# Rebalance of the attention phase: second-norm statistics joined on GpSimd, router-logit copy on ScalarE, first-expert weight split moved later

A Trainium2 kernel in raw Bass, reviewed for correctness before it was run.

## The reference

~~~python
import numpy as np
import jax
import jax.numpy as jnp
def _softmax(x, axis=-1):
    return jax.nn.softmax(x, axis=axis)
def _gelu(x):
    return jax.nn.gelu(x, approximate=True)
def _silu(x):
    return jax.nn.silu(x)
def _sigmoid(x):
    return jax.nn.sigmoid(x)
def _layernorm(x, axis=-1, eps=1e-05):
    m = jnp.mean(x, axis=axis, keepdims=True)
    v = jnp.var(x, axis=axis, keepdims=True)
    return (x - m) / jnp.sqrt(v + eps)
def _scatter_add(tgt, idx, src, axis=0):
    return tgt.at[idx].add(src)
def _segment_sum(src, seg, n):
    return jax.ops.segment_sum(src, seg, n)
kernel_name = 'mk_flamingo_gated_d1_seqx_r4_15c073'
def setup_inputs(seed: int=0):
    np.random.seed(seed)
    _w = jnp.asarray
    def _rec_inputs():
        import jax
        import jax.numpy as jnp
        _rk = jax.random.key(seed)
        x = -0.0003929 + 0.9999 * jax.random.normal(jax.random.fold_in(_rk, 1), (4, 1024, 256), jnp.float32)
        _lenS = 1024 - jax.random.randint(jax.random.fold_in(_rk, 7), (4,), 0, max(1, 1024 // 4) + 1, jnp.int32)
        _lenS2 = 77 - jax.random.randint(jax.random.fold_in(_rk, 8), (4,), 0, max(1, 77 // 4) + 1, jnp.int32)
        _ctx_1024P = jax.random.normal(jax.random.fold_in(_rk, 11), (4, 16, 256), jnp.float32)
        _ctx_1024c = jax.random.dirichlet(jax.random.fold_in(_rk, 511), 0.3 * jnp.ones((16,), jnp.float32), (4, 77))
        _ctx_1024t = jnp.einsum('bsk,bkd->bsd', _ctx_1024c, _ctx_1024P)
        _ctx_1024t = _ctx_1024t * jax.lax.rsqrt(jnp.mean(jnp.square(_ctx_1024t)) + 1e-12) * 0.953939
        ctx_1024 = 2.81802e-05 + 1.00001 * (_ctx_1024t + 0.3 * jax.random.normal(jax.random.fold_in(_rk, 611), (4, 77, 256), jnp.float32))
        fside_1xSxS2_0 = 0.000675642 + 1.00031 * jax.random.normal(jax.random.fold_in(_rk, 12), (1, 1024, 77), jnp.float32)
        _g = jax.random.normal(jax.random.fold_in(_rk, 9001), (2, 1), jnp.float32)
        _g = jnp.sign(_g) * jnp.maximum(jnp.abs(_g), 1.0) + (_g == 0) * 1.0
        g_xattn = _g[0]
        g_ffn = _g[1]
        return (x, ctx_1024, fside_1xSxS2_0, g_xattn, g_ffn)
    x, ctx_1024, fside_1xSxS2_0, g_xattn, g_ffn = _rec_inputs()
    def _L0_xattn_setup():
        import jax, jax.numpy as jnp
        import numpy as np
        import math
        D = 256
        B, S = (8, 512)
        def _proj(x, W1, b1, W2, b2):
            h = jnp.einsum('bsd,od->bso', x, W1) + b1
            return jnp.einsum('bsd,od->bso', h, W2) + b2
        key = jax.random.key(seed)
        ks = jax.random.split(key, 8)
        q = jax.random.normal(ks[0], (B, S, D), dtype=jnp.float32)
        k = jax.random.normal(ks[1], (B, S, D), dtype=jnp.float32)
        v1 = jax.random.normal(ks[2], (B, S, D), dtype=jnp.float32)
        mask = jax.random.normal(ks[3], (1, S, S), dtype=jnp.float32)
        lim = 1.0 / math.sqrt(D)
        W1 = jax.random.uniform(ks[4], (D, D), jnp.float32, -lim, lim)
        b1 = jax.random.uniform(ks[5], (D,), jnp.float32, -lim, lim)
        W2 = jax.random.uniform(ks[6], (D, D), jnp.float32, -lim, lim)
        b2 = jax.random.uniform(ks[7], (D,), jnp.float32, -lim, lim)
        return {'q': q, 'k': k, 'v1': v1, 'mask': mask, 'W1': W1, 'b1': b1, 'W2': W2, 'b2': b2}
    _L0_xattn_all = _L0_xattn_setup()
    _L0_xattn_in = {k: v for k, v in _L0_xattn_all.items() if k in ('W1', 'b1', 'W2', 'b2')}
    del _L0_xattn_all
    def _L0_ffn_setup():
        import jax, jax.numpy as jnp
        import numpy as np
        B, S, DIM, FFN, E = (4, 512, 256, 1024, 8)
        key = jax.random.key(seed)
        k0, k1, k2, k3 = jax.random.split(key, 4)
        scale = 0.02
        return {'hidden_states': jax.random.normal(k0, (B, S, DIM), jnp.float32), 'router_w': jax.random.normal(k1, (DIM, E), jnp.float32) * scale, 'router_b': jnp.zeros((E,), jnp.float32), 'w1': jax.random.normal(k2, (E, DIM, 2 * FFN), jnp.float32) * scale, 'w2': jax.random.normal(k3, (E, FFN, DIM), jnp.float32) * scale}
    _L0_ffn_all = _L0_ffn_setup()
    _L0_ffn_in = {k: v for k, v in _L0_ffn_all.items() if k in ('router_w', 'router_b', 'w1', 'w2')}
    del _L0_ffn_all
    return {'x': x, 'ctx_1024': ctx_1024, 'fside_1xSxS2_0': fside_1xSxS2_0, 'g_xattn': g_xattn, 'g_ffn': g_ffn, 'L0_xattn_W1': _L0_xattn_in['W1'], 'L0_xattn_b1': _L0_xattn_in['b1'], 'L0_xattn_W2': _L0_xattn_in['W2'], 'L0_xattn_b2': _L0_xattn_in['b2'], 'L0_ffn_router_w': _L0_ffn_in['router_w'], 'L0_ffn_router_b': _L0_ffn_in['router_b'], 'L0_ffn_w1': _L0_ffn_in['w1'], 'L0_ffn_w2': _L0_ffn_in['w2']}
def reference(x, ctx_1024, fside_1xSxS2_0, g_xattn, g_ffn, L0_xattn_W1, L0_xattn_b1, L0_xattn_W2, L0_xattn_b2, L0_ffn_router_w, L0_ffn_router_b, L0_ffn_w1, L0_ffn_w2):
    import jax
    import jax.numpy as jnp
    def _L0_xattn_ref(q, k, v1, mask, W1, b1, W2, b2):
        import jax, jax.numpy as jnp
        import numpy as np
        import math
        D = 256
        B, S = (8, 512)
        def _proj(x, W1, b1, W2, b2):
            h = jnp.einsum('bsd,od->bso', x, W1) + b1
            return jnp.einsum('bsd,od->bso', h, W2) + b2
        qp = _proj(q, W1, b1, W2, b2)
        kp = _proj(k, W1, b1, W2, b2)
        scale = 1.0 / math.sqrt(qp.shape[-1])
        qk = jnp.einsum('bqd,bkd->bqk', qp, kp) * scale
        qk = qk + mask
        attn = jax.nn.softmax(qk, axis=-1)
        return jnp.einsum('bqk,bkd->bqd', attn, v1)
    def _L0_ffn_ref(hidden_states, router_w, router_b, w1, w2):
        import jax, jax.numpy as jnp
        import numpy as np
        B, S, DIM, FFN, E = (4, 512, 256, 1024, 8)
        b, s, d = hidden_states.shape
        x = hidden_states.reshape(-1, d)
        logits = x @ router_w + router_b
        route = jax.nn.softmax(logits, axis=1)
        max_prob = jnp.max(route, axis=1, keepdims=True)
        max_ind = jnp.argmax(route, axis=1)
        out = jnp.zeros_like(x)
        num_experts = w1.shape[0]
        for e in range(num_experts):
            h = x @ w1[e]
            a, g = jnp.split(h, 2, axis=1)
            y = jax.nn.silu(a) * g @ w2[e]
            out = jnp.where((max_ind == e)[:, None], y, out)
        out = out * max_prob
        return out.reshape(b, s, d)
    x = x + jnp.tanh(g_xattn[0]) * _L0_xattn_ref(_layernorm(x, axis=-1), ctx_1024, ctx_1024, fside_1xSxS2_0, L0_xattn_W1, L0_xattn_b1, L0_xattn_W2, L0_xattn_b2)
    x = x + jnp.tanh(g_ffn[0]) * _L0_ffn_ref(_layernorm(x, axis=-1), L0_ffn_router_w, L0_ffn_router_b, L0_ffn_w1, L0_ffn_w2)
    return x
_drawn_inputs = setup_inputs
def setup_inputs(seed=0):
    import zlib
    import numpy as np
    out = dict(_drawn_inputs(seed))
    spreads = {'L0_ffn_router_b': (0.0, 0.8)}
    factors = {'L0_xattn_b1': 8.0,
     'L0_xattn_W2': 3.224,
     'L0_xattn_b2': 8.0,
     'L0_ffn_router_w': 8.0,
     'L0_ffn_w1': 8.0,
     'L0_ffn_w2': 8.0}
    for name, (base, spread) in spreads.items():
        noise = np.random.default_rng([zlib.crc32(name.encode()), seed]).standard_normal(out[name].shape)
        drawn = base * np.exp(spread * noise) if base else spread * noise
        out[name] = jnp.asarray(drawn.astype(out[name].dtype))
    for name, factor in factors.items():
        out[name] = (out[name] * factor).astype(out[name].dtype)
    return out
~~~

## The kernel before

This version passed the check below.

Parts that the change does not touch are left out, as marked.

~~~python
from contextlib import ExitStack
import concourse.bass as bass
from concourse import mybir
FP32 = mybir.dt.float32
FP32R = mybir.dt.float32r
I32 = mybir.dt.int32
FP16 = mybir.dt.float16
ALU = mybir.AluOpType
ACT = mybir.ActivationFunctionType
AX = mybir.AxisListType
P = 128
def flamingo_block(nc, x, ctx_kv, mask, g_xattn, g_ffn, w1, b1, w2, b2, router_w, router_b, e_w1, e_w2, out):
    B, S, D = x.shape
    KEYS = ctx_kv.shape[1]
    E, _, F2 = e_w1.shape
    F = F2 // 2
    DC = D // P
    NG = S // P
    N = B * S
    NT = N // P
    KB = B * KEYS
    EPS = 1e-5
    SCALE = float(D) ** -0.5
    XW = D + E
    ROW = XW + 2
    KW = KEYS + E
    MIN_TILES = 3
    PIECES = 3
    PW = F2
    EW = PIECES * PW
    MAXT = NT + MIN_TILES * (E - 1)
    COLS = MAXT + 2
    HALF = 512
    HC = HALF // P
    ROUNDS = ((0, 3), (3, 6), (6, NG))
    FIRST = 4
    RES = 4
    RW = D + 1
    assert N <= 4096 and B % 2 == 0
    assert DC == 2 and F == 2 * HALF and (F // P) * D == PW and D * F2 == DC * P * PW
    x_groups = x.rearrange("b (s p) d -> s p b d", p=P)
    mask_groups = mask.rearrange("a (s p) k -> p (a s) k", p=P)
    out_rows = out.rearrange("b s d -> (b s) d")
    rows = nc.dram_tensor("residual_rows", (N, ROW), FP32).ap()
    rows_gate = rows.rearrange("(b s p) c -> b p s c", b=B, p=P)[:, :, :, D:D + 1]
    rows_groups = rows.rearrange("(b s p) c -> s p b c", b=B, p=P)
    e_w1_pieces = e_w1.rearrange("e (k p) n -> (e k) p n", p=P)
    e_w2_pieces = e_w2.rearrange("e (c p) n -> e p c n", p=P)
    with ExitStack() as top:
        def buffers(stack, make):
            return lambda name, shape, dt=FP32: stack.enter_context(make(name, shape, dt))
        sb = buffers(top, nc.sbuf_tensor)
        def sem(name):
            return top.enter_context(nc.semaphore(name))
        w_hi = sb("w_hi", [P, 2 * EW], FP32R)
        w_lo = sb("w_lo", [P, 2 * EW], FP32R)
        staging = sb("staging", [P, PIECES * PW])
        ident = sb("ident", [P, P])
        tanh_g = sb("tanh_g", [P, 2])
# ... lines 60 to 66 left out
        x_stack = ExitStack()
        x_all = buffers(x_stack, nc.sbuf_tensor)("x_all", [P, NG, B, ROW])
        x_stack.close()
        slot_hot = sb1("slot_hot", [P, NG, P, B], FP16)
        col_hot = sb1("col_hot", [P, NG, COLS, B], FP16)
        slot_iota = sb1("slot_iota", [P, P, B], FP16)
        col_iota = sb1("col_iota", [P, COLS, B], FP16)
        sb1("x_rest", [P, NG * B * ROW - (NT + B) * (P + COLS) // 2])
        mask_in = sb1("mask_in", [P, NG, KEYS])
        mask_c = sb1("mask_c", [P, 2, B, KEYS])
        bias_c = sb1("bias_c", [P, KB])
        keys_t = sb1("keys_t", [P, DC, B, KW])
        values = sb1("values", [KEYS, B, XW])
        router_c = sb1("router_c", [P, DC, E])
        router_b_all = sb1("router_b_all", [P, E])
        bn1 = sb1("bn1", [P, NG, B, 6])
        mv1 = sb1("mv1", [P, NG, B, 2])
        rstd1 = sb1("rstd1", [P, NG, B])
        bn2 = sb1("bn2", [P, 2, B, 6])
        mv2 = sb1("mv2", [P, 2, B, 2])
        rstd2 = sb1("rstd2", [P, NG, B])
        var_eps1 = sb1("var_eps1", [P, NG, B])
        var_eps2 = sb1("var_eps2", [P, 2, B])
        minus_half = sb1("minus_half", [P, 3 * B])
        x_t = sb1("x_t", [P, 2, DC, B * P])
        masked = sb1("masked", [P, 2, B, KEYS])
        neg_max = sb1("neg_max", [P, 2, B])
        probs = sb1("probs", [P, 2, B, KEYS])
        prob_sum = sb1("prob_sum", [P, 2, B])
        prob_inv = sb1("prob_inv", [P, 2, B])
        probs_t = sb1("probs_t", [KEYS, 2, B * P])
        logits = sb1("logits", [P, NT, E])
        not_before = sb1("not_before", [P, P], FP16)
        ones = sb1("ones", [P, P], FP16)
        restart = sb1("restart", [P, E, NT], FP16)
        expert_m8 = sb1("expert_m8", [P, E])
        token_v = sb1("token_v", [P, NT], FP16)
# ... lines 104 to 106 left out
        sb0 = buffers(prep, nc.sbuf_tensor)
        ctx_in = sb0("ctx_in", [KEYS, B, D])
        w1_in, w2_in, w1_c, w2_t = (sb0(name, [P, DC, D]) for name in ("w1_in", "w2_in", "w1_c", "w2_t"))
        w1_mean = sb0("w1_mean", [P, 2, DC])
# ... lines 111 to 261 left out
        W_CHUNK = PW // 2
        EARLY = 5
        QUARTERS = 4
        QW = PW // QUARTERS
        N_CHUNK = PIECES * PW // W_CHUNK
        block = top.enter_context(nc.Block())
        @block.sync
        def _(sp):
# ... lines 270 to 272 left out
            for g in range(NG):
                sp.dma_start(x_all[:, g, :, 0:D], x_groups[g]).then_inc(x_loaded[g], 16)
            for k in range(PIECES):
                if k:
# ... lines 277 to 282 left out
            for g in range(NG):
                sp.wait_ge(rstd2_ready, g + 1)
                sp.dma_start(rows_groups[g], x_all[:, g]).then_inc(first_stored if g < FIRST else rows_stored, 16)
            sp.wait_ge(first_stored, 16 * FIRST)
            sp.wait_ge(rows_stored, 16 * (NG - FIRST))
# ... lines 288 to 291 left out
            for p in range(PIECES, E * PIECES):
                e, k = divmod(p, PIECES)
                sp.wait_ge(w_ready, p + 1 - PIECES)
                sp.wait_ge(piece_loaded, 16 * p)
                at = staging[:, k * PW:(k + 1) * PW]
# ... lines 297 to 301 left out
        def _(pool):
            step = [0]
            def link(instruction):
                step[0] += 1
                instruction.then_inc(pool_step, 1)
                pool.wait_ge(pool_step, step[0])
            link(nc.gpsimd.memset(ident[:], 0.0))
            nc.gpsimd.affine_select(out=ident[:], in_=ident[:], compare_op=ALU.not_equal, fill=1.0, base=0,
                                    pattern=[[-1, P]], channel_multiplier=1).then_inc(consts_ready, 1)
            nc.gpsimd.memset(mean_of[:], 1.0 / D)
            nc.gpsimd.memset(minus_half[:], -0.5).then_inc(consts_ready, 1)
            nc.gpsimd.memset(restart[:], 1.0)
            link(nc.gpsimd.memset(not_before[:], 0.0))
            nc.gpsimd.memset(restart[:, :, 0], 0.0)
            nc.gpsimd.affine_select(out=not_before[:], in_=not_before[:], compare_op=ALU.is_gt, fill=-1.0, base=0,
                                    pattern=[[1, P]], channel_multiplier=-1)
            nc.gpsimd.memset(ones[:], 1.0)
            nc.gpsimd.iota(part_iota[:], [[0, 1]], base=0, channel_multiplier=1, allow_small_or_imprecise_dtypes=True)
            nc.gpsimd.iota(expert_m8[:], [[1, E]], base=-E, channel_multiplier=0, allow_small_or_imprecise_dtypes=True)
            token_of = token_v[:].rearrange("p (g b) -> p g b", b=B)
            for h in range(2):
                nc.gpsimd.iota(token_of[:, :, h * (B // 2):(h + 1) * (B // 2)], [[P, NG], [S, B // 2]],
                               base=h - (1 - h) * (N // 2), channel_multiplier=1,
                               allow_small_or_imprecise_dtypes=True).then_inc(consts_ready, 1)
            def norm1(first_group, end_group):
                n = (end_group - first_group) * B
                at = slice(first_group, end_group)
                pool.wait_ge(mv1_ready, end_group)
                link(nc.gpsimd.tensor_scalar(var_eps1[:, at], mv1[:, at, :, 1], EPS, None, ALU.add))
                nc.gpsimd.tensor_tensor(out=rstd1[:, at], in0=var_eps1[:, at],
                                        in1=minus_half[:, 0:n].rearrange("p (g b) -> p g b", b=B),
                                        op=ALU.pow).then_inc(rstd1_ready, end_group - first_group)
            def mask1(g):
                if g == 0:
                    pool.wait_ge(mask_loaded, 16)
                    pool.wait_ge(bias_ready, 1)
                if g >= 2:
                    pool.wait_ge(masked_ready, g - 1)
                nc.gpsimd.tensor_tensor(out=mask_c[:, g % 2], in0=bias_c[:].rearrange("p (b k) -> p b k", b=B),
                                        in1=mask_in[:, g:g + 1, :].to_broadcast([P, B, KEYS]),
                                        op=ALU.add).then_inc(mask_c_ready, 1)
            def norm2(g):
                r = g % 2
                pool.wait_ge(mv2_ready, g + 1)
                link(nc.gpsimd.tensor_scalar(var_eps2[:, r], mv2[:, r, :, 1], EPS, None, ALU.add))
                link(nc.gpsimd.tensor_tensor(out=rstd2[:, g], in0=var_eps2[:, r], in1=minus_half[:, 0:B], op=ALU.pow))
                nc.gpsimd.tensor_copy(x_all[:, g, :, XW + 1], rstd2[:, g])
                nc.gpsimd.tensor_tensor(out=x_all[:, g, :, XW], in0=mv2[:, r, :, 0], in1=rstd2[:, g],
                                        op=ALU.mult).then_inc(rstd2_ready, 1)
                link(nc.gpsimd.tensor_tensor(out=logit_tmp[:], in0=x_all[:, g, :, D:XW],
                                             in1=rstd2[:, g].unsqueeze(2).to_broadcast([P, B, E]), op=ALU.mult))
                if g == 0:
                    pool.wait_ge(router_b_loaded, 16)
                nc.gpsimd.tensor_tensor(out=logits[:, g * B:(g + 1) * B], in0=logit_tmp[:],
                                        in1=router_b_all[:].unsqueeze(1).to_broadcast([P, B, E]),
                                        op=ALU.add).then_inc(logits_ready, 1)
            def low0(c):
                pool.wait_ge(w_hi_ready, c + 1)
                at = slice(c * W_CHUNK, (c + 1) * W_CHUNK)
                lo = nc.gpsimd.tensor_tensor(out=w_lo[:, at], in0=staging[:, at], in1=w_hi[:, at].bitcast(FP32),
                                             op=ALU.subtract)
                if c % 2:
                    lo.then_inc(w_ready, 1)
            for g in range(EARLY - 1):
                norm1(g, g + 1)
            mask1(0)
            mask1(1)
            norm1(EARLY - 1, EARLY)
            for i in range(NG + 2):
                if 2 <= i + 1 < NG:
                    mask1(i + 1)
                if i < NG - EARLY:
                    norm1(EARLY + i, EARLY + i + 1)
                if 0 <= i - 2 < NG:
                    norm2(i - 2)
                if 0 <= i - 1 < N_CHUNK:
                    low0(i - 1)
                if i == NG - 1:
                    pool.wait_ge(first_stored, 16 * FIRST)
                    nc.gpsimd.iota(slot_iota[:], [[1, P], [0, B]], base=0, channel_multiplier=0,
                                   allow_small_or_imprecise_dtypes=True)
                    nc.gpsimd.iota(col_iota[:], [[1, COLS], [0, B]], base=0, channel_multiplier=0,
                                   allow_small_or_imprecise_dtypes=True).then_inc(iotas_ready, 1)
            def gather_rows(t, index):
                pool.indirect_dma_start(x_sorted[:], None, rows, bass.IndirectOffsetOnAxis(ap=index, axis=0),
                                        bounds_check=last_row(t), oob_is_err=False).then_inc(gathered, 16)
            def last_row(t):
                return N - 1 if isinstance(t, int) else pool.snap((t >> 6) + (N - 1))
            pool.wait_ge(gate_stored, 16 * B)
            pool.wait_ge(lists_ready, 1)
            for t in range(3):
                if t:
                    pool.wait_ge(xnorm_ready, t)
                    pool.wait_ge(res_ready, t)
                gather_rows(t, idx_gather[:, t:t + 1])
            pool.wait_ge(lists_ready, 3)
            pool.wait_ge(tables_ready, 1)
            last_tile = pool.value_load(last_sorted[:, 0:1], min_val=E * MIN_TILES - 1, max_val=MAXT - 1)
            total = pool.snap(last_tile + 1)
            def index_copies(t):
                pool.wait_ge(gathered, t * 16 + 32)
                if not (isinstance(t, int) and t == 1):
                    pool.wait_ge(scattered, t * 16 - 16)
                nc.gpsimd.tensor_copy(idx_now[:, 0:1], idx_gather[:, bass.ds(t + 2, 1)]).then_inc(idx_now_ready, 1)
                nc.gpsimd.tensor_copy(idx_now[:, 1:2], idx_scatter[:, bass.ds(t - 1, 1)]).then_inc(idx_now_ready, 1)
                pool.wait_ge(idx_now_ready, t * 2)
            def scatter(t, tile_rows):
                limit = last_row(t)
                pool.wait_ge(out_ready, t + 2)
                pool.indirect_dma_start(out_rows, bass.IndirectOffsetOnAxis(ap=idx_now[:, 1:2], axis=0), tile_rows[:],
                                        None, bounds_check=limit, oob_is_err=False).then_inc(scattered, 16)
            def low_part(t):
                piece = pool.value_load(tile_piece[:, bass.ds(t, 1)], min_val=0, max_val=E * PIECES - 1)
                with pool.If(piece > 0):
                    src = pool.snap((piece % PIECES) * PW)
                    dst = pool.snap(((piece // PIECES) & 1) * EW + src)
                    pool.wait_ge(w_hi_ready, piece + (N_CHUNK - PIECES + 1))
                    for q in range(QUARTERS):
                        lo = nc.gpsimd.tensor_tensor(out=w_lo[:, bass.ds(dst + q * QW, QW)],
                                                     in0=staging[:, bass.ds(src + q * QW, QW)],
                                                     in1=w_hi[:, bass.ds(dst + q * QW, QW)].bitcast(FP32),
                                                     op=ALU.subtract)
                    lo.then_inc(w_ready, 1)
            def tile(t):
                index_copies(t)
# ... lines 427 to 435 left out
            pool.wait_ge(scattered, last_tile * 16)
            nc.gpsimd.tensor_copy(idx_now[:, 1:2], idx_scatter[:, bass.ds(last_tile, 1)]).then_inc(idx_now_ready, 1)
            pool.wait_ge(idx_now_ready, last_tile * 2 + 1)
            scatter(last_tile, out_last)
# ... lines 440 to 442 left out
        def _(act):
# ... lines 444 to 451 left out
            act.wait_ge(ctxt_psum, 1)
            nc.scalar.copy(ctx_t[:, 0], ps_s[0][:, 0:KB]).then_inc(ctxt_ready[0], 1)
            act.wait_ge(gates_loaded, 32)
            nc.scalar.activation(tanh_g[:], gates_in[:], ACT.Tanh).then_inc(tanh_ready, 1)
            act.wait_ge(m_psum, 1)
            nc.scalar.copy(m_t[:], ps_p[:].rearrange("p (c d) -> p c d", c=DC)).then_inc(mt_ready, 1)
            def copy_xt(g):
                act.wait_ge(xt1_psum, g + 1)
                if g >= 2:
                    act.wait_ge(scores_psum, g - 1)
                for k in range(DC):
                    last = nc.scalar.copy(x_t[:, g % 2, k], ps_xt[k][:])
                last.then_inc(xt1_ready, 1)
            act.wait_ge(kp_psum, 1)
            act.wait_ge(bq_step, 1)
            nc.scalar.activation(kp_t[:, 0], ps_o[0][:, 0:KB], ACT.Identity, bias=bq[:, 0:1]).then_inc(kp_ready[0], 1)
            copy_xt(0)
            act.wait_ge(keys_psum, 1)
            nc.scalar.mul(keys_t[:, 0, :, 0:KEYS], ps_p[:, 0:KB].rearrange("p (b k) -> p b k", b=B), SCALE
                          ).then_inc(keys_ready, 1)
            def high0(c):
                if c % 2 == 0:
                    act.wait_ge(piece_loaded, 16 * (c // 2 + 1))
                at = slice(c * W_CHUNK, (c + 1) * W_CHUNK)
                nc.scalar.copy(w_hi[:, at], staging[:, at]).then_inc(w_hi_ready, 1)
            def copy_pt(g):
                act.wait_ge(pt_psum, g + 1)
                if g >= 2:
                    act.wait_ge(attn_psum, B * (g - 1))
                nc.scalar.copy(probs_t[:, g % 2], ps_p[0:KEYS, :]).then_inc(pt_ready, 1)
            def softmax(g):
                r = g % 2
                act.wait_ge(max_ready, g + 1)
                if g >= 2:
                    act.wait_ge(pt_psum, g - 1)
                    act.wait_ge(inv_ready, g - 1)
                for b in range(B):
                    last = nc.scalar.activation(probs[:, r, b], masked[:, r, b], ACT.Exp, bias=neg_max[:, r, b:b + 1],
                                                accum_out=prob_sum[:, r, b:b + 1])
                last.then_inc(probs_ready, 1)
            for i in range(NG + 1):
                if i + 1 < NG:
                    copy_xt(i + 1)
                if 0 <= i - 1 < NG:
                    copy_pt(i - 1)
                if i < NG:
                    softmax(i)
                if i < N_CHUNK:
                    high0(i)
            act.wait_ge(centered, 1)
            nc.scalar.activation(work_e[:], work_b[:], ACT.Exp).then_inc(gate_exp, 1)
            act.wait_ge(tab_psum, 1)
            nc.scalar.copy(tables[:], ps_p[0:4, 0:P]).then_inc(tables_ready, 1)
            act.wait_ge(tables_ready, 1)
            last_tile = act.value_load(last_sorted[:, 0:1], min_val=E * MIN_TILES - 1, max_val=MAXT - 1)
            total = act.snap(last_tile + 1)
            def x_high(t):
                act.wait_ge(xt_psum, t + 1)
                nc.scalar.copy(xt_hi[:], px[:, 0:D].rearrange("p (k n) -> p k n", k=DC)).then_inc(xhi_ready, 1)
            def residual_copy(t):
                act.wait_ge(gathered, t * 16 + 16)
                act.wait_ge(gathered, t * 16 + 16)
                nc.scalar.copy(residual[:, bass.ds((t & (RES - 1)) * RW, RW)], x_sorted[:, 0:RW]).then_inc(res_ready, 1)
            def gate_half(t, j, start):
                act.wait_ge(up_psum[j], t + 1)
# ... lines 517 to 519 left out
            def h_high(t, j, start):
                act.wait_ge(ht_psum[j], t + 1)
                if not start:
                    act.wait_ge(down_psum[j], t + j)
                nc.scalar.copy(ht_hi[:, j], ph[j][:]).then_inc(hhi_ready[j], 1)
            residual_copy(0)
            x_high(0)
            def tile(t, start):
# ... lines 528 to 531 left out
                gate_half(t, 1, start)
                piece = act.value_load(tile_piece[:, bass.ds(t, 1)], min_val=0, max_val=E * PIECES - 1)
                first = act.value_load(tile_first[:, bass.ds(t, 1)], min_val=0, max_val=MAXT)
                h_high(t, 0, start)
                with act.If(piece > 0):
                    slot = ((piece // PIECES) & 1) * EW
                    src = (piece % PIECES) * PW
                    act.wait_ge(down_psum[1], first + 1)
                    act.wait_ge(piece_loaded, (piece + 1) * 16)
                    act.wait_ge(piece_loaded, (piece + 1) * 16)
                    nc.scalar.copy(w_hi[:, bass.ds(slot + src, PW)], staging[:, bass.ds(src, PW)]).then_inc(w_hi_ready, 1)
                h_high(t, 1, start)
            tile(0, True)
# ... lines 545 to 547 left out
        def _(dve):
# ... lines 549 to 559 left out
            dve.wait_ge(w1_loaded, 16)
            nc.vector.tensor_reduce(w1_mean[:, 0], w1_in[:], AX.X, ALU.add).then_inc(w1c_step, 1)
            dve.wait_ge(w1c_step, 1)
            nc.vector.tensor_scalar(w1_mean[:, 1], w1_mean[:, 0], 1.0 / D, None, ALU.mult).then_inc(w1c_step, 1)
            dve.wait_ge(w1c_step, 2)
            nc.vector.tensor_tensor(out=w1_c[:], in0=w1_in[:], in1=w1_mean[:, 1].unsqueeze(2).to_broadcast([P, DC, D]),
                                    op=ALU.subtract).then_inc(w1c_step, 1)
            dve.wait_ge(ctxt_psum, 1)
            nc.vector.tensor_copy(ctx_t[:, 1], ps_s[1][:, 0:KB]).then_inc(ctxt_ready[1], 1)
            dve.wait_ge(router_mean_psum, 1)
            nc.vector.tensor_tensor(out=router_c[:], in0=router_in[:],
                                    in1=ps_xt[0][:, 0:E].unsqueeze(1).to_broadcast([P, DC, E]),
                                    op=ALU.subtract).then_inc(router_c_ready, 1)
            dve.wait_ge(router_c_ready, 1)
            nc.vector.tensor_copy(keys_t[:, :, :, KEYS:KW],
# ... lines 575 to 577 left out
            dve.wait_ge(bq_psum, 1)
            nc.vector.tensor_tensor(out=bq[:], in0=ps_l[:, E:E + DC], in1=b2_in[:], op=ALU.add).then_inc(bq_step, 1)
            dve.wait_ge(bq_step, 1)
            nc.vector.tensor_copy(bq_wide[:], bq[:].unsqueeze(2).to_broadcast([P, DC, P])).then_inc(bq_step, 1)
            stats1(2)
            dve.wait_ge(kp_psum, 1)
            nc.vector.tensor_scalar(kp_t[:, 1], ps_s[0][:, 0:KB], bq[:, 1:2], None, ALU.add).then_inc(kp_ready[1], 1)
            dve.wait_ge(tanh_ready, 1)
            dve.wait_ge(ctx_loaded, 16)
            nc.vector.tensor_scalar(values[:, :, 0:D], ctx_in[:], tanh_g[0:KEYS, 0:1], None, ALU.mult
                                    ).then_inc(values_ready, 1)
            dve.wait_ge(mc_psum, 1)
            nc.vector.tensor_copy(m_c[:], ps_o[1][:].rearrange("p (c d) -> p c d", c=DC)).then_inc(mc_ready, 1)
            stats1(3)
            dve.wait_ge(keys_psum, 1)
            nc.vector.tensor_scalar(keys_t[:, 1, :, 0:KEYS], ps_o[1][:, 0:KB].rearrange("p (b k) -> p b k", b=B), SCALE,
                                    None, ALU.mult).then_inc(keys_ready, 1)
            dve.wait_ge(bias_psum, 1)
            nc.vector.tensor_scalar(bias_c[:], ps_s[1][:, 0:KB], SCALE, None, ALU.mult).then_inc(bias_ready, 1)
            stats1(4)
            def router_values():
                dve.wait_ge(vr_psum, 1)
                nc.vector.tensor_scalar(values[:, :, D:XW], ps_l[0:KEYS, 16:16 + B * E].rearrange("p (b e) -> p b e", b=B),
                                        tanh_g[0:KEYS, 0:1], None, ALU.mult).then_inc(vr_ready, 1)
            def mask_and_max(g):
                r = g % 2
                scored = ps_s[r][:, 0:B * KW].rearrange("p (b k) -> p b k", b=B)
                dve.wait_ge(scores_psum, g + 1)
                dve.wait_ge(mask_c_ready, g + 1)
                if g >= 2:
                    dve.wait_ge(probs_ready, g - 1)
                dve.wait_ge(rstd1_ready, g + 1)
                for b in range(B):
                    last = nc.vector.scalar_tensor_tensor(out=masked[:, r, b], in0=scored[:, b, 0:KEYS],
                                                          scalar=rstd1[:, g, b:b + 1], in1=mask_c[:, r, b],
                                                          op0=ALU.mult, op1=ALU.add)
                last.then_inc(masked_ready, 1)
                nc.vector.tensor_copy(x_all[:, g, :, D:XW], scored[:, :, KEYS:KW]).then_inc(x_logits_ready, 1)
                dve.wait_ge(masked_ready, g + 1)
                nc.vector.tensor_reduce(neg_max[:, r], masked[:, r], AX.X, ALU.max, negate=True).then_inc(max_ready, 1)
            def invert_sums(g):
                r = g % 2
                dve.wait_ge(probs_ready, g + 1)
                nc.vector.reciprocal(prob_inv[:, r], prob_sum[:, r]).then_inc(inv_ready, 1)
                dve.wait_ge(inv_ready, g + 1)
            def add_attention(g):
                r = g % 2
                dve.wait_ge(x_logits_ready, g + 1)
                for b in range(B):
                    dve.wait_ge(attn_psum, B * g + b + 1)
                    nc.vector.scalar_tensor_tensor(out=x_all[:, g, b, 0:XW], in0=ps_o[(B * g + b) % 3][:, 0:XW],
                                                   scalar=prob_inv[:, r, b:b + 1], in1=x_all[:, g, b, 0:XW],
                                                   op0=ALU.mult, op1=ALU.add).then_inc(x1_ready, 1)
            def stats2(g):
                r = g % 2
                dve.wait_ge(x1_ready, B * (g + 1))
                for b in range(B):
                    last = nc.vector.bn_stats(bn2[:, r, b], x_all[:, g, b, 0:D])
                last.then_inc(bn2_ready, 1)
                dve.wait_ge(bn2_ready, g + 1)
                if g >= 2:
                    dve.wait_ge(rstd2_ready, g - 1)
                for b in range(B):
                    last = nc.vector.bn_aggr(mv2[:, r, b], bn2[:, r, b])
                last.then_inc(mv2_ready, 1)
            for i in range(NG + 2):
                if i < NG:
                    mask_and_max(i)
                if 0 <= i - 2 < NG:
                    invert_sums(i - 2)
                    add_attention(i - 2)
                    stats2(i - 2)
                if i == 0:
                    router_values()
                if i < NG - EARLY:
                    stats1(EARLY + i)
            step = [0]
            def link(instruction):
                step[0] += 1
                instruction.then_inc(route_step, 1)
# ... lines 658 to 664 left out
            link(nc.vector.tensor_reduce(best[:], logits[:], AX.X, ALU.max))
            nc.vector.tensor_tensor(out=work_b[:], in0=logits[:], in1=over_experts(best[:]), op=ALU.subtract
                                    ).then_inc(centered, 1)
            dve.wait_ge(centered, 1)
            link(nc.vector.scalar_tensor_tensor(out=work_a[:], in0=work_b[:], scalar=0.0, in1=over_tiles(expert_m8[:]),
                                                op0=ALU.is_equal, op1=ALU.mult))
            link(nc.vector.tensor_reduce(first[:], work_a[:], AX.X, ALU.min))
            nc.vector.tensor_tensor(out=onehot[:], in0=expert_m8[:].unsqueeze(2).to_broadcast([P, E, NT]),
                                    in1=first[:].unsqueeze(1).to_broadcast([P, E, NT]),
                                    op=ALU.is_equal).then_inc(onehot_ready, 1)
            dve.wait_ge(gate_exp, 1)
            link(nc.vector.tensor_reduce(best[:], work_e[:], AX.X, ALU.add))
            link(nc.vector.reciprocal(recip[:], best[:]))
            nc.vector.tensor_scalar(gate[:], recip[:], tanh_g[:, 1:2], None, ALU.mult).then_inc(gate_ready, 1)
            nc.vector.memset(bounds[:, 0:1], 0.0)
            cum_et = cum[:].rearrange("p (e t) -> p e t", t=NT)
# ... lines 681 to 703 left out
            for first_group, end_group in ROUNDS:
# ... lines 705 to 714 left out
                nc.vector.tensor_tensor(out=col_hot[:, at], in0=col_hot[:, at], in1=of_token(token_v[:], COLS),
                                        op=ALU.mult).then_inc(hot_ready, 1)
            dve.wait_ge(lists_step, 1)
            link(nc.vector.tensor_scalar(past_hole[:], ps_s[0][:, 0:COLS], 0.0, None, ALU.is_gt))
            nc.vector.scalar_tensor_tensor(out=idx_gather[:], in0=ps_s[0][:, 0:COLS], scalar=float(N // 2),
                                           in1=past_hole[:], op0=ALU.add, op1=ALU.subtract).then_inc(lists_ready, 1)
            nc.vector.tensor_scalar(empty[:], ps_s[0][:, 0:COLS], 0.0, float(N), ALU.is_equal, ALU.mult
                                    ).then_inc(lists_ready, 1)
            dve.wait_ge(lists_ready, 2)
            nc.vector.tensor_tensor(out=idx_scatter[:], in0=idx_gather[:], in1=empty[:], op=ALU.add).then_inc(lists_ready, 1)
            link(nc.vector.tensor_scalar(tab_w[:, 0], bounds[:, 0:E], part_iota[:], None, ALU.is_le))
            link(nc.vector.tensor_tensor(out=tab_w[:, 1], in0=tab_w[:, 0], in1=bounds[:, 0:E], op=ALU.mult))
# ... lines 727 to 735 left out
            nc.vector.scalar_tensor_tensor(out=tab[:, 2:3], in0=tab_k[:, 2:3], scalar=float(E * PIECES),
                                           in1=tab_k[:, 2:3], op0=ALU.is_lt, op1=ALU.mult).then_inc(tab_ready, 1)
            def norm(t):
                dve.wait_ge(gathered, t * 16 + 16)
                if not (isinstance(t, int) and t == 0):
                    dve.wait_ge(xt_psum, t)
                nc.vector.tensor_scalar(x_norm[:], x_sorted[:, 0:D], x_sorted[:, XW + 1:XW + 2], x_sorted[:, XW:XW + 1],
                                        ALU.mult, ALU.subtract).then_inc(xnorm_ready, 1)
            def x_low(t):
                dve.wait_ge(xhi_ready, t + 1)
                nc.vector.tensor_tensor(out=xt_lo[:], in0=px[:, 0:D].rearrange("p (k n) -> p k n", k=DC),
                                        in1=xt_hi[:].bitcast(FP32), op=ALU.subtract).then_inc(xlo_ready, 1)
            def multiply(t, j, start):
                dve.wait_ge(silu_ready[j], t + 1)
# ... lines 750 to 753 left out
            def h_low(t, j):
                dve.wait_ge(hhi_ready[j], t + 1)
                nc.vector.tensor_tensor(out=ht_lo[:, j], in0=ph[j][:], in1=ht_hi[:, j].bitcast(FP32),
                                        op=ALU.subtract).then_inc(hlo_ready[j], 1)
            def finish(t, tile_rows):
                if tile_rows is out_tile and not (isinstance(t, int) and t == 0):
                    dve.wait_ge(scattered, t * 16)
                dve.wait_ge(down_psum[1], t + 2)
                nc.vector.scalar_tensor_tensor(out=tile_rows[:], in0=py[:, 0:D], scalar=residual[:, bass.ds((t & (RES - 1)) * RW + D, 1)],
                                               in1=residual[:, bass.ds((t & (RES - 1)) * RW, D)], op0=ALU.mult,
                                               op1=ALU.add).then_inc(out_ready, 1)
            def tile(t, start):
                multiply(t, 0, start)
# ... lines 767 to 785 left out
        def _(pe):
# ... lines 787 to 862 left out
            def scores(g):
                pe.wait_ge(xt1_ready, g + 1)
                if g >= 2:
                    pe.wait_ge(max_ready, g - 1)
                    pe.wait_ge(x_logits_ready, g - 1)
                for b in range(B):
                    for k in range(DC):
                        last = mm(ps_s[g % 2][:, b * KW:(b + 1) * KW], x_t[:, g % 2, k, b * P:(b + 1) * P],
                                  keys_t[:, k, b], start=k == 0, stop=k == DC - 1)
                last.then_inc(scores_psum, 1)
            def attend(g):
                pe.wait_ge(pt_ready, g + 1)
# ... lines 875 to 939 left out
                for c in range(HC):
                    last = nc.tensor.transpose(ph[j][:, c * P:(c + 1) * P], hidden[:, j, c * P:(c + 1) * P], ident[:])
                last.then_inc(ht_psum[j], 1)
            def down(t, j, slot):
                n = 0
                for c in range(HC):
                    for ht, ws in ((ht_hi, (w_hi, w_lo)), (ht_lo, (w_hi,))):
                        for w in ws:
                            last = mm(py[:, 0:D], ht[:, j, c * P:(c + 1) * P],
                                      w[:, bass.ds(slot + (DC * PW + (j * HC + c) * D), D)],
                                      start=j == 0 and n == 0, stop=j == 1 and n == 3 * HC - 1)
                            n += 1
                last.then_inc(down_psum[j], 1)
            pe.sem_inc(down_psum[1], 1)
            transpose_x(0)
            pe.wait_ge(w_ready, PIECES)
            pe.wait_ge(lists_ready, 2)
            up(0, 0, 0)
            up(0, 1, 0)
            transpose_x(1)
            pe.wait_ge(tables_ready, 1)
            last_tile = pe.value_load(last_sorted[:, 0:1], min_val=E * MIN_TILES - 1, max_val=MAXT - 1)
            total = pe.snap(last_tile + 1)
            transpose_h(0, 0, start=True)
            expert_now = pe.alloc_register("expert_now")
            expert_old = pe.alloc_register("expert_old")
            pe.reg_mov(expert_now, 0)
            pe.reg_mov(expert_old, 0)
            with pe.Fori(1, total) as t:
                now = pe.snap(expert_now)
                old = pe.snap(expert_old)
                pe.wait_ge(w_ready, now * PIECES + DC)
                up(t, 0, (now & 1) * EW)
                transpose_h(t - 1, 1)
# ... lines 974 to 977 left out
                pe.wait_ge(out_ready, t)
                pe.wait_ge(w_ready, old * PIECES + PIECES)
                down(t - 1, 0, (old & 1) * EW)
                pe.wait_ge(hlo_ready[1], t)
# ... lines 982 to 987 left out
            pe.wait_ge(out_ready, last_tile + 1)
            pe.wait_ge(w_ready, old * PIECES + PIECES)
            down(last_tile, 0, (old & 1) * EW)
            pe.wait_ge(hlo_ready[1], last_tile + 1)
            down(last_tile, 1, (old & 1) * EW)
_INS = ['x', 'ctx_1024', 'fside_1xSxS2_0', 'g_xattn', 'g_ffn', 'L0_xattn_W1', 'L0_xattn_b1', 'L0_xattn_W2',
        'L0_xattn_b2', 'L0_ffn_router_w', 'L0_ffn_router_b', 'L0_ffn_w1', 'L0_ffn_w2']
def kernel(**inputs):
# ... lines 996 to 1000 left out
    for name in _INS:
        a = np.ascontiguousarray(inputs[name])
        arrays[f"in_{name}"] = a
        args.append(nc.dram_tensor(f"in_{name}", a.shape, mybir.dt.from_np(a.dtype), kind="ExternalInput").ap())
    x = inputs["x"]
    args.append(nc.dram_tensor("out_0", x.shape, mybir.dt.from_np(np.dtype("float32")), kind="ExternalOutput").ap())
# ... lines 1007 to 1010 left out
~~~

## The change

The change takes work off VectorE during the eight attention groups. For the first six groups GpSimd joins the even and odd halves of the second norm's `bn_stats` itself, so in that norm `bn_aggr` is needed only for the last two, and ScalarE now copies the router logits out of the scores bank. The high/low split of the first expert's weights moves behind ScalarE's attention loop, where ScalarE and GpSimd have room. TensorE starts the first up-projection once the two `w1` pieces are split, without waiting for the `w2` piece.

~~~diff
--- before.py
+++ after.py
@@ -33,8 +33,9 @@
     HALF = 512
     HC = HALF // P
     ROUNDS = ((0, 3), (3, 6), (6, NG))
     FIRST = 4
+    JOINED = NG - 2
     RES = 4
     RW = D + 1
     assert N <= 4096 and B % 2 == 0
     assert DC == 2 and F == 2 * HALF and (F // P) * D == PW and D * F2 == DC * P * PW
@@ -84,8 +85,9 @@
         rstd1 = sb1("rstd1", [P, NG, B])
         bn2 = sb1("bn2", [P, 2, B, 6])
         mv2 = sb1("mv2", [P, 2, B, 2])
         rstd2 = sb1("rstd2", [P, NG, B])
+        parts2 = sb1("parts2", [P, 6, B])
         var_eps1 = sb1("var_eps1", [P, NG, B])
         var_eps2 = sb1("var_eps2", [P, 2, B])
         minus_half = sb1("minus_half", [P, 3 * B])
         x_t = sb1("x_t", [P, 2, DC, B * P])
@@ -342,9 +344,20 @@
                                         op=ALU.add).then_inc(mask_c_ready, 1)
             def norm2(g):
                 r = g % 2
                 pool.wait_ge(mv2_ready, g + 1)
-                link(nc.gpsimd.tensor_scalar(var_eps2[:, r], mv2[:, r, :, 1], EPS, None, ALU.add))
+                if g < JOINED:
+                    even, odd = bn2[:, r, :, 0:3], bn2[:, r, :, 3:6]
+                    nc.gpsimd.tensor_tensor(out=parts2[:, 0], in0=even[:, :, 1], in1=odd[:, :, 1], op=ALU.subtract)
+                    nc.gpsimd.tensor_tensor(out=parts2[:, 1], in0=even[:, :, 2], in1=odd[:, :, 2], op=ALU.add)
+                    link(nc.gpsimd.tensor_tensor(out=parts2[:, 2], in0=even[:, :, 1], in1=odd[:, :, 1], op=ALU.add))
+                    nc.gpsimd.tensor_scalar(mv2[:, r, :, 0], parts2[:, 2], 0.5, None, ALU.mult)
+                    nc.gpsimd.tensor_scalar(parts2[:, 4], parts2[:, 1], 1.0 / D, EPS, ALU.mult, ALU.add)
+                    link(nc.gpsimd.tensor_tensor(out=parts2[:, 3], in0=parts2[:, 0], in1=parts2[:, 0], op=ALU.mult))
+                    link(nc.gpsimd.tensor_scalar(parts2[:, 5], parts2[:, 3], 0.25, None, ALU.mult))
+                    link(nc.gpsimd.tensor_tensor(out=var_eps2[:, r], in0=parts2[:, 5], in1=parts2[:, 4], op=ALU.add))
+                else:
+                    link(nc.gpsimd.tensor_scalar(var_eps2[:, r], mv2[:, r, :, 1], EPS, None, ALU.add))
                 link(nc.gpsimd.tensor_tensor(out=rstd2[:, g], in0=var_eps2[:, r], in1=minus_half[:, 0:B], op=ALU.pow))
                 nc.gpsimd.tensor_copy(x_all[:, g, :, XW + 1], rstd2[:, g])
                 nc.gpsimd.tensor_tensor(out=x_all[:, g, :, XW], in0=mv2[:, r, :, 0], in1=rstd2[:, g],
                                         op=ALU.mult).then_inc(rstd2_ready, 1)
@@ -373,16 +386,18 @@
                 if i < NG - EARLY:
                     norm1(EARLY + i, EARLY + i + 1)
                 if 0 <= i - 2 < NG:
                     norm2(i - 2)
-                if 0 <= i - 1 < N_CHUNK:
-                    low0(i - 1)
+                if 0 <= i - (NG - 1) < 2:
+                    low0(i - (NG - 1))
                 if i == NG - 1:
                     pool.wait_ge(first_stored, 16 * FIRST)
                     nc.gpsimd.iota(slot_iota[:], [[1, P], [0, B]], base=0, channel_multiplier=0,
                                    allow_small_or_imprecise_dtypes=True)
                     nc.gpsimd.iota(col_iota[:], [[1, COLS], [0, B]], base=0, channel_multiplier=0,
                                    allow_small_or_imprecise_dtypes=True).then_inc(iotas_ready, 1)
+            for c in range(2, 2 * DC):
+                low0(c)
             def gather_rows(t, index):
                 pool.indirect_dma_start(x_sorted[:], None, rows, bass.IndirectOffsetOnAxis(ap=index, axis=0),
                                         bounds_check=last_row(t), oob_is_err=False).then_inc(gathered, 16)
             def last_row(t):
@@ -393,8 +408,11 @@
                 if t:
                     pool.wait_ge(xnorm_ready, t)
                     pool.wait_ge(res_ready, t)
                 gather_rows(t, idx_gather[:, t:t + 1])
+                if t == 0:
+                    for c in range(2 * DC, N_CHUNK):
+                        low0(c)
             pool.wait_ge(lists_ready, 3)
             pool.wait_ge(tables_ready, 1)
             last_tile = pool.value_load(last_sorted[:, 0:1], min_val=E * MIN_TILES - 1, max_val=MAXT - 1)
             total = pool.snap(last_tile + 1)
@@ -478,8 +496,12 @@
                 act.wait_ge(pt_psum, g + 1)
                 if g >= 2:
                     act.wait_ge(attn_psum, B * (g - 1))
                 nc.scalar.copy(probs_t[:, g % 2], ps_p[0:KEYS, :]).then_inc(pt_ready, 1)
+            def copy_logits(g):
+                act.wait_ge(scores_psum, g + 1)
+                scored = ps_s[g % 2][:, 0:B * KW].rearrange("p (b k) -> p b k", b=B)
+                nc.scalar.copy(x_all[:, g, :, D:XW], scored[:, :, KEYS:KW]).then_inc(x_logits_ready, 1)
             def softmax(g):
                 r = g % 2
                 act.wait_ge(max_ready, g + 1)
                 if g >= 2:
@@ -494,11 +516,12 @@
                     copy_xt(i + 1)
                 if 0 <= i - 1 < NG:
                     copy_pt(i - 1)
                 if i < NG:
+                    copy_logits(i)
                     softmax(i)
-                if i < N_CHUNK:
-                    high0(i)
+            for c in range(N_CHUNK):
+                high0(c)
             act.wait_ge(centered, 1)
             nc.scalar.activation(work_e[:], work_b[:], ACT.Exp).then_inc(gate_exp, 1)
             act.wait_ge(tab_psum, 1)
             nc.scalar.copy(tables[:], ps_p[0:4, 0:P]).then_inc(tables_ready, 1)
@@ -611,9 +634,8 @@
                     last = nc.vector.scalar_tensor_tensor(out=masked[:, r, b], in0=scored[:, b, 0:KEYS],
                                                           scalar=rstd1[:, g, b:b + 1], in1=mask_c[:, r, b],
                                                           op0=ALU.mult, op1=ALU.add)
                 last.then_inc(masked_ready, 1)
-                nc.vector.tensor_copy(x_all[:, g, :, D:XW], scored[:, :, KEYS:KW]).then_inc(x_logits_ready, 1)
                 dve.wait_ge(masked_ready, g + 1)
                 nc.vector.tensor_reduce(neg_max[:, r], masked[:, r], AX.X, ALU.max, negate=True).then_inc(max_ready, 1)
             def invert_sums(g):
                 r = g % 2
@@ -630,17 +652,20 @@
                                                    op0=ALU.mult, op1=ALU.add).then_inc(x1_ready, 1)
             def stats2(g):
                 r = g % 2
                 dve.wait_ge(x1_ready, B * (g + 1))
+                if 2 <= g < JOINED + 2:
+                    dve.wait_ge(rstd2_ready, g - 1)
                 for b in range(B):
                     last = nc.vector.bn_stats(bn2[:, r, b], x_all[:, g, b, 0:D])
-                last.then_inc(bn2_ready, 1)
-                dve.wait_ge(bn2_ready, g + 1)
-                if g >= 2:
-                    dve.wait_ge(rstd2_ready, g - 1)
-                for b in range(B):
-                    last = nc.vector.bn_aggr(mv2[:, r, b], bn2[:, r, b])
-                last.then_inc(mv2_ready, 1)
+                if g < JOINED:
+                    last.then_inc(mv2_ready, 1)
+                else:
+                    last.then_inc(bn2_ready, 1)
+                    dve.wait_ge(bn2_ready, g - JOINED + 1)
+                    for b in range(B):
+                        last = nc.vector.bn_aggr(mv2[:, r, b], bn2[:, r, b])
+                    last.then_inc(mv2_ready, 1)
             for i in range(NG + 2):
                 if i < NG:
                     mask_and_max(i)
                 if 0 <= i - 2 < NG:
@@ -951,9 +976,9 @@
                             n += 1
                 last.then_inc(down_psum[j], 1)
             pe.sem_inc(down_psum[1], 1)
             transpose_x(0)
-            pe.wait_ge(w_ready, PIECES)
+            pe.wait_ge(w_ready, DC)
             pe.wait_ge(lists_ready, 2)
             up(0, 0, 0)
             up(0, 1, 0)
             transpose_x(1)
~~~

## The check

The check is the build for the chip, then a run in the instruction-level simulator with its race detector on. The run must end, and the outputs must be finite and agree with the reference within bounds. The ways it can end:

A. it passes
B. a data race: two accesses to the same memory (SBUF, PSUM or DRAM) that nothing orders, a PSUM bank conflict among them
C. a semaphore race: a wait that different increments can meet, or an increment or clear that is not ordered with a wait and can change what the wait sees
D. deadlock or hang: instructions wait on each other for ever, whether the build finds the cycle, the simulator stops, or the run times out
E. NaN or inf turns up in an output or on the way
F. wrong values: finite, but they differ from the reference by more than the check allows
G. a read of memory that was never written or still holds another tile's data, or an access out of bounds
H. the build refuses the kernel: no space, an operand or instruction that the hardware rules do not allow, or a check of the builder such as low-precision accumulation
I. the chip stops the program with an error

## The review, before the run

Sizes used: B=4, NG=8, D=256, KEYS=77, E=8, KW=85, JOINED=6, N_CHUNK=6, PIECES=3, DC=2.

**Scores bank `ps_s[g % 2]` (least trusted).**
- TensorE fills it and signals `scores_psum`.
- `mask_and_max(g)` on VectorE waits for `scores_psum >= g+1` and reads columns 0:77 of each block in four `scalar_tensor_tensor` instructions.
- The new `copy_logits(g)` on ScalarE has one wait, `act.wait_ge(scores_psum, g + 1)`, and reads columns 77:85 of the same blocks.
- 4·85 = 340 fp32 columns fit one 2 KiB bank, and both engines read all 128 partitions.
- Nothing orders the two. ScalarE reaches `max_ready` only afterwards, in `softmax(g)`, and VectorE waits for `x_logits_ready` only in `add_attention(g)`, two iterations later.
- Before, both reads were on VectorE and therefore serial. The shown phase-two pairs on one bank (`x_high`/`x_low`, `h_high`/`h_low`) are chained by a semaphore.
- The Trainium skill's page "PSUM — Partial Sum Buffer" says that ScalarE and VectorE on one bank and quadrant at once collide, read against read and disjoint columns included.
- One increment releases both engines, so overlap is likely in practice. A wait on `masked_ready` in `copy_logits` would close it.
- The doubt is whether the detector counts two reads.

**Reuse of the bank.** `scores(g)` still waits for `max_ready` and `x_logits_ready` at g-1, which covers both readers of g-2. The later list matmuls into `ps_s[0]` follow VectorE work that comes after `x_logits_ready`. Safe.

**`x_all` logits columns.** ScalarE writes D:XW, and `add_attention` waits for `x_logits_ready >= g+1` before reading 0:XW. Safe.

**`bn2`, `mv2`.**
- For g<6, `mv2_ready` rides on the last `bn_stats`, and GpSimd waits for g+1.
- Slot reuse for g=2..7 waits for `rstd2_ready >= g-1`, which `norm2(g-2)` posts after its last read of `bn2` and `mv2`.
- `bn_aggr(6)` overwrites `mv2[:, 0]` only after `norm2(4)`.
- `bn2_ready` is waited at 1 and 2 for g=6 and 7, matching its two increments. Column 1 of `mv2` is read only where `bn_aggr` wrote it. Safe.

**`parts2`.** Rows 0, 1 and 2 are complete at the first `link`, row 4 precedes the linked row 3, and row 5 and `var_eps2` are linked. The next group's writes follow these links. Safe.

**Numerics.** With 128 even and 128 odd elements, the mean is half the sum of the two means. The variance is (M2e+M2o)/256 + 0.25·(me−mo)². The code computes this, provided `bn_stats` emits count, mean and count·variance per half.

**Deadlock.**
- GpSimd blocks at i=7 in `low0(0)` until ScalarE leaves its loop.
- By then `norm2(5)` has set `rstd2_ready` to 6, which is all that `stats2(7)` asks for.
- `mask1(7)` ran at i=6 and `norm1(7)` at i=2, so VectorE, TensorE and ScalarE can finish.
- `scores(i)` already needed `copy_xt(i)`, which follows `copy_logits(i-2)`, so no new cycle appears.
- Chunks 4 and 5 run after the first gather is issued, and the next gather needs nothing from them.

**Weights.** `w_ready` rises at c=1, 3 and 5. A value of 2 covers chunks 0–3, which are the two `w1` pieces that `up(0, ...)` reads, and `w_hi` is ordered through `w_hi_ready`. `down` still waits for `old * PIECES + PIECES`, that is 3. `low_part` waits for piece+4, which is 7 for piece 3, after six chunk increments. Staging refills wait for `w_ready`. Safe.

**Space and operands.** `parts2` adds 96 bytes per partition. The new GpSimd instructions touch only SBUF, and ScalarE reads PSUM and writes fp32 to SBUF. A tight allocation is a small risk, since some allocations are not shown.

Chances: A 0.34, B 0.52, C 0.02, D 0.03, E 0.01, F 0.03, G 0.01, H 0.03, I 0.01.

Forecast: B.

## The result

The version failed with a data race.

~~~text
PsumBankConflict: PSUM bank conflict (core 0): Activation READ(ps_s0) and the earlier DVE READ(ps_s0) both use PSUM bank 2, partitions 0-31, and nothing orders them: the earlier instruction is DVE instruction #58 and engine Activation is only synchronized with DVE instructions through #45. Two engines may not access one 2048-byte PSUM bank within the same 32-partition quadrant at the same time, reads included and whether or not their bytes overlap (here partitions 0-127 on DVE and 0-127 on Activation): the bank is one single-ported RAM per partition and the hardware does not arbitrate. On trn2 the NEFF runs to completion and NRT reports TRAINIUM_NC_ERROR_TYPE_PSUM_COLLISION (NRT_EXEC_COMPLETED_WITH_ERR, code 1004), a colliding read can return corrupted data and a colliding Activation or DVE write is mostly dropped; measured for every pairing of a PE write, an Activation read or write and a DVE read or write in one block, clean across quadrants and across banks. Order the two with a semaphore wait, or put them on different banks. (neuron-cc's scheduler fences such pairs, in a pass concourse does not run; Tile serializes the accesses to each PSUM bank.)
Prior Instruction I-1182 : DVE TensorScalarPtr out=[dt.float32@masked_set+231:[[616, 128], [1, 77]]] in=[dt.float32@ps_s0_set+255:[[512, 128], [1, 77]], dt.float32@rstd1_set+3:[[32, 128], [1, 1]], dt.float32@mask_c_set+231:[[616, 128], [1, 77]]] op0=AluOpType.mult reverse0=False op1=AluOpType.add reverse1=False apply_transpose=False is_tensor_scalar_addr=False is_scalar_tensor_tensor=True is_tensor_tensor_scan=False negate_second_output=False  update:S[masked_ready]++1
Current Instruction I-781 : ACT TensorCopy wait:S[scores_psum]>=1 out=[dt.float32@x_all_set+256:[[8512, 128], [266, 4], [1, 8]]] in=[dt.float32@ps_s0_set+77:[[512, 128], [85, 4], [1, 8]]]  update:S[x_logits_ready]++1
~~~

## The repair

A later version passed the same check. Against the failing version:

~~~diff
--- before.py
+++ after.py
@@ -492,19 +492,19 @@
                     act.wait_ge(piece_loaded, 16 * (c // 2 + 1))
                 at = slice(c * W_CHUNK, (c + 1) * W_CHUNK)
                 nc.scalar.copy(w_hi[:, at], staging[:, at]).then_inc(w_hi_ready, 1)
             def copy_pt(g):
                 act.wait_ge(pt_psum, g + 1)
                 if g >= 2:
                     act.wait_ge(attn_psum, B * (g - 1))
                 nc.scalar.copy(probs_t[:, g % 2], ps_p[0:KEYS, :]).then_inc(pt_ready, 1)
             def copy_logits(g):
-                act.wait_ge(scores_psum, g + 1)
+                act.wait_ge(masked_ready, g + 1)
                 scored = ps_s[g % 2][:, 0:B * KW].rearrange("p (b k) -> p b k", b=B)
                 nc.scalar.copy(x_all[:, g, :, D:XW], scored[:, :, KEYS:KW]).then_inc(x_logits_ready, 1)
             def softmax(g):
                 r = g % 2
                 act.wait_ge(max_ready, g + 1)
                 if g >= 2:
                     act.wait_ge(pt_psum, g - 1)
                     act.wait_ge(inv_ready, g - 1)
                 for b in range(B):
~~~

## Why

**The fault.** The change moved the router-logit read of the scores bank from VectorE to ScalarE. The removed VectorE line was `nc.vector.tensor_copy(x_all[:, g, :, D:XW], scored[:, :, KEYS:KW])`, and it followed the four masking instructions on the same engine. The new `copy_logits(g)` reads the same `ps_s[g % 2]` after one wait, `act.wait_ge(scores_psum, g + 1)`.

`mask_and_max(g)` on VectorE also waits for `scores_psum` at g+1, and then reads that bank four times. Both readers therefore start from one TensorE increment, though VectorE also waits for `mask_c_ready` and `rstd1_ready`. Nothing after it orders one against the other. ScalarE waits for `max_ready` only later, in `softmax(g)`. In the printed lines VectorE waits for `x_logits_ready` only in `add_attention(g)`.

**The message, counted out.**
- The VectorE instruction reads `ps_s0_set+255`, and 255 = 3·85, so b=3.
- It takes `rstd1_set+3`. The index there is g·4+b, so g=0. It writes `masked_set+231` = 3·77 in slot 0. It is the last masking instruction of group 0 and carries the `masked_ready` increment.
- The ScalarE instruction waits for `scores_psum` at 1, reads from `ps_s0_set+77` with steps [85, 4] and [1, 8], and writes from `x_all_set+256`. That is `copy_logits(0)`.
- The columns are disjoint (0:77 and 77:85 of each block). The four blocks take 340 fp32 columns of one 512-column bank, on the same partitions, so the conflict stands.
- The tool places ScalarE after VectorE #45 at most, while the reader is #58.

**The repair.** It replaces that wait with `act.wait_ge(masked_ready, g + 1)`. `masked_ready` rises once per group, on the last of the four masking reads, so g+1 means that VectorE has finished with the bank for group g. The old wait is not lost, because VectorE passed `scores_psum` at g+1 before it could raise `masked_ready`.

The other direction was already ordered. For g below 6, VectorE next reads this bank after `scores(g + 2)`, which waits for `x_logits_ready` at g+1; for the last two groups its own wait in `add_attention` comes before the later printed read of `ps_s[0]`. No cycle is added: nothing before the masking instructions of group g waits for that group's logits.

This cures the fault, since the two reads can no longer overlap. The VectorE `tensor_reduce` that follows reads `masked` and writes `neg_max`, both in SBUF, so the copy can still run beside it.

**Not involved.** The repair leaves `parts2`, the `JOINED` branches, the moved `high0`/`low0` calls and `pe.wait_ge(w_ready, DC)` as they were, and that version passed.

**Not settled.** The message shows group 0 only. By the printed code every group has the same gap, but no run shows a report for the others. Which instruction VectorE #45 is cannot be read from the printed lines.

## On a chip

Yes, it can do harm: the Trainium skill's page "PSUM — Partial Sum Buffer" measured a ScalarE read against a VectorE read of one bank and quadrant, disjoint columns included, as a `PSUM_COLLISION` (status 1004) with mostly wrong data in the colliding reads. Here that could corrupt attention scores or router logits. Whether the two reads overlap in time in this kernel was not run on a chip.

## The review in hindsight

The review was right. The deciding step was to list both readers of `ps_s[g % 2]`, note that `copy_logits(g)` has only `scores_psum` as its wait, and look for an edge to VectorE in either direction. The wait it suggested, `masked_ready` in `copy_logits`, is the repair.

One real flaw is the hedge "The doubt is whether the detector counts two reads", which kept 0.34 on a pass. The same bullet list had just stated that the hardware collides read against read.

The kernel also gave a hint that the review did not use. Where one TensorE signal already released both engines, they read differently named PSUM tensors: after `ctxt_psum`, `ps_s[0]` and `ps_s[1]`; after `kp_psum`, `ps_o[0]` and `ps_s[0]`; after `keys_psum`, `ps_p` and `ps_o[1]`. The new copy was the exception among the printed lines.

## What to carry to other kernels

When a PSUM read moves to another engine, list every other access to that bank: the bank rule is between two engines, so the old engine's own reads of the bank, which could not conflict with it before, now can. Two engines that wait on the same producer semaphore are ordered by that wait after the producer, not against each other. Judge by bank and 32-partition quadrant, not by bytes, because two engines' reads of disjoint columns can still collide. Check that something orders the second reader after the first reader's last access, such as a wait for a semaphore raised by that access, or that the data lie in different banks or quadrants, and check the next use of the bank in the same way.
